# A change to a kernel

A Trainium2 kernel in Tile for eight cores. Each change is traced through the code before it is run; then its result is given, and at the end why.

## The inputs

From the reference program:

~~~python
kernel_name = 'mk_xattn_ffn_d2_seqx_r4_e722a4'
~~~

The reference program's inputs, by name, type and shape, before any split over the cores:

~~~text
x: bfloat16 [4, 512, 512]
ctx_1024: bfloat16 [4, 512, 256]
fside_BxSx2_0: bfloat16 [4, 512, 2]
L0_xattn_Wq: bfloat16 [128, 256]
L0_xattn_bq: bfloat16 [128]
L0_xattn_Wk: bfloat16 [128, 256]
L0_xattn_bk: bfloat16 [128]
L0_ffn_router_weight: bfloat16 [512]
L0_ffn_router_bias: bfloat16 [1]
L0_ffn_w1: bfloat16 [512, 2048]
L0_ffn_b1: bfloat16 [2048]
L0_ffn_w2: bfloat16 [2048, 512]
L0_ffn_b2: bfloat16 [512]
L1_xattn_Wq: bfloat16 [512, 512]
L1_xattn_Wkv: bfloat16 [256, 1024]
L1_xattn_Wout: bfloat16 [512, 512]
L1_xattn_bout: bfloat16 [512]
L1_ffn_weight: bfloat16 [512, 512]
L1_ffn_bias: bfloat16 [512]
~~~

## The kernel

This version passes the check below.

~~~python
import numpy as np
import concourse.bass as bass
from concourse import mybir
from concourse.libnrt import PhysicalAddress, get_dma_mask_from_physical, logical_to_physical_core_id
A = mybir.AluOpType
F = mybir.ActivationFunctionType
AX = mybir.AxisListType
BF = mybir.dt.bfloat16
F32 = mybir.dt.float32
EPS = 1e-5
MAGIC = 12582912.0
GUARD = 0.97 * (60.0 * 4.0) ** 2
def input_shard_spec():
    return {
        "x": (("core_a", "core_b"), "hbm", None),
        "ctx_1024": (("core_a", "core_b"), None, None),
        "fside_BxSx2_0": (("core_a", "core_b"), None, None),
    }
def route_to_rank0(arm, rank):
    base = arm.logical - arm.logical % 8
    dst = logical_to_physical_core_id(base, arm.node_id_4, trn_type="TRN2")
    src = logical_to_physical_core_id(base + rank, arm.node_id_4, trn_type="TRN2")
    return PhysicalAddress.from_phys(dst, node_id=arm.node_id_4), get_dma_mask_from_physical(src, dst)
def kernel(tc, ins, outs):
    nc = tc.nc
    out = outs[0]
    x_in = ins["x"][0]
    ctx_in = ins["ctx_1024"][0]
    pos_in = ins["fside_BxSx2_0"][0]
    bf_np = mybir.dt.np(BF)
    ident_np = np.eye(128, dtype=np.float32).astype(bf_np)
    freqs = 10000.0 ** (-np.arange(4, dtype=np.float64) / 4.0) / (2.0 * np.pi)
    f8 = np.repeat(freqs, 2)
    sgn = np.tile(np.array([-1.0, 1.0]), 4)
    cst = np.zeros((128, 36), np.float32)
    cst[:, 0:16] = np.tile(f8 * sgn, 2)[None]
    cst[:, 16:32] = np.tile(f8, 2)[None]
    for i in range(4):
        cst[:, 32 + i] = (np.arange(128) // 16) % 4 == i
    ident_d = nc.inline_tensor(ident_np, name="ident_c")
    cst_d = nc.inline_tensor(cst, name="cst_c")
    pid = nc.vector.partition_id()
    ENG = mybir.EngineType
    with (
        tc.sbuf_pool(name="sb", bufs=1) as sb,
        tc.sbuf_pool(name="wk", bufs=2) as wk,
        tc.sbuf_pool(name="pt", bufs=3) as ptp,
        tc.psum_pool(name="lg", bufs=2) as lgp,
        tc.psum_pool(name="mm", bufs=3) as mmp,
        tc.psum_pool(name="avp", bufs=1) as avp,
    ):
        def mm_ps(dt=F32):
            return mmp.tile([128, 512] if dt == F32 else [128, 1024], dt, name="mm")
        def lg_ps():
            return lgp.tile([128, 1024], F32, name="lg")
        def vcopy(d, s):
            nc.vector.tensor_copy(d, s)
        def acopy(d, s):
            nc.scalar.copy(d, s)
        cstt = sb.tile([128, 36], F32, name="cstt")
        pos = sb.tile([128, 4, 2], BF, name="pos")
        ident = sb.tile([128, 128], BF, name="ident")
        ctx_sb = sb.tile([128, 4, 256], BF, name="ctx_sb")
        wqk = sb.tile([128, 2, 256], BF, name="wqk")
        bqk = sb.tile([128, 2], BF, name="bqk")
        x_sb = sb.tile([128, 2, 512], BF, name="x_sb")
        wkv = sb.tile([128, 2, 1024], BF, name="wkv")
        w1 = sb.tile([128, 4, 2048], BF, name="w1")
        b1r = sb.tile([16, 128], BF, name="b1r")
        bc = sb.tile([128, 4, 512], BF, name="bc")
        rb = sb.tile([128, 1], BF, name="rb")
        w2 = sb.tile([128, 16, 512], BF, name="w2")
        wq1 = sb.tile([128, 4, 512], BF, name="wq1")
        wl = sb.tile([128, 4, 512], BF, name="wl")
        wout = sb.tile([128, 4, 512], BF, name="wout")
        every = [sb.tile([128, 2, 8, 256], BF, name=f"every{t}") for t in range(2)]
        mine = [sb.tile([128, 512], BF, name=f"mine{t}") for t in range(2)]
        ov = out.rearrange("b (h t p) d -> p t (b h) d", h=2, t=2)
        with (tc.collective(replica_groups=[list(range(8))], shared_outs=[every[0][:], every[1][:]], sems=4) as cc,
              tc.manual_schedule(engines={ENG.PE, ENG.Activation, ENG.SP, ENG.DVE, ENG.Pool})):
            nc.sync.dma_start(out=ctx_sb[:], in_=ctx_in.rearrange("(k p) c -> p k c", p=128))
            nc.scalar.dma_start(out=ident[:], in_=ident_d[:, :])
            nc.scalar.dma_start(out=wqk[:, 1, :], in_=ins["L0_xattn_Wk"][:, :])
            nc.sync.dma_start(out=wqk[:, 0, :], in_=ins["L0_xattn_Wq"][:, :])
            nc.scalar.dma_start(out=pos[:], in_=pos_in.rearrange("(k p) c -> p k c", p=128))
            nc.scalar.dma_start(out=cstt[:], in_=cst_d[:, :])
            nc.scalar.preload_act_table(F.Exp)
            nc.gpsimd.dma_start(out=bqk[:, 1:2], in_=ins["L0_xattn_bk"][:].unsqueeze(1))
            nc.gpsimd.dma_start(out=bqk[:, 0:1], in_=ins["L0_xattn_bq"][:].unsqueeze(1))
            nc.sync.dma_start(out=wkv[:, :, 512:1024], in_=ins["L1_xattn_Wkv"].rearrange("(k p) c -> p k c", p=128)[:, :, 512:1024])
            nc.sync.dma_start(out=x_sb[:], in_=x_in.rearrange("(t p) d -> p t d", p=128))
            nc.sync.dma_start(out=wkv[:, :, 0:512], in_=ins["L1_xattn_Wkv"].rearrange("(k p) c -> p k c", p=128)[:, :, 0:512])
            nc.gpsimd.dma_start(out=b1r[:], in_=ins["L0_ffn_b1"].rearrange("(j p) -> j p", p=128))
            nc.gpsimd.dma_start(out=rb[:], in_=ins["L0_ffn_router_bias"][:].partition_broadcast(128))
            nc.gpsimd.dma_start(out=bc[:, 3, :], in_=ins["L0_ffn_router_weight"][:].partition_broadcast(128))
            for k in range(4):
                nc.sync.dma_start(out=w1[:, k, :], in_=ins["L0_ffn_w1"][k * 128:(k + 1) * 128, :])
            nc.sync.dma_start(out=bc[:, 0, :], in_=ins["L0_ffn_b2"][:].partition_broadcast(128))
            for k in range(4):
                nc.sync.dma_start(out=w2[:, 4 * k:4 * k + 4, :], in_=ins["L0_ffn_w2"][k * 512:(k + 1) * 512, :].rearrange("(k p) c -> p k c", p=128))
            nc.sync.dma_start(out=wq1[:], in_=ins["L1_xattn_Wq"].rearrange("(k p) c -> p k c", p=128))
            nc.sync.dma_start(out=bc[:, 1, :], in_=ins["L1_xattn_bout"][:].partition_broadcast(128))
            nc.sync.dma_start(out=wl[:], in_=ins["L1_ffn_weight"].rearrange("(k p) c -> p k c", p=128))
            nc.sync.dma_start(out=wout[:], in_=ins["L1_xattn_Wout"].rearrange("(k p) c -> p k c", p=128))
            nc.sync.dma_start(out=bc[:, 2, :], in_=ins["L1_ffn_bias"][:].partition_broadcast(128))
            neghalf = sb.tile([128, 1], F32, name="neghalf")
            nc.vector.memset(neghalf[:], -0.5)
            ones_f = sb.tile([128, 128], F32, name="ones_f")
            nc.vector.memset(ones_f[:], 1.0 / (512.0 * 512.0))
            vp = sb.tile([128, 4, 32, 18], BF, name="vp")
            nc.gpsimd.memset(vp[:, :, :, 16:18], 1.0)
            def transpose_to(ps, srcs, o=0):
                for i, s in enumerate(srcs):
                    nc.tensor.transpose(ps[:, o + i * 128:o + (i + 1) * 128], s, ident[:])
            def ln_st(pieces, tag):
                n = len(pieces)
                st = wk.tile([128, n, 6], F32, name="st_" + tag)
                for i, s in enumerate(pieces):
                    nc.vector.bn_stats(st[:, i, :], s)
                return st, tag
            def ln_ag(st, tag):
                mv = wk.tile([128, 2], F32, name="mv_" + tag)
                rs = wk.tile([128, 1], F32, name="rs_" + tag)
                nm = wk.tile([128, 1], F32, name="nm_" + tag)
                nc.vector.bn_aggr(mv[:], st[:])
                nc.vector.tensor_scalar_add(mv[:, 1:2], mv[:, 1:2], EPS)
                nc.gpsimd.tensor_tensor(rs[:], mv[:, 1:2], neghalf[:], op=A.pow)
                return mv, rs, nm
            def ln_s(pieces, tag):
                return ln_ag(*ln_st(pieces, tag))
            def ln_f(mv, rs, nm):
                nc.vector.tensor_scalar(nm[:], mv[:, 0:1], rs[:], -1.0, op0=A.mult, op1=A.mult)
                return rs, nm
            def ln_a(pieces, tag):
                return ln_f(*ln_s(pieces, tag))
            def ln_h(src, rs, nm, h, act=True):
                nc.vector.tensor_scalar(h[:, 0:256], src[:, 0:256], rs[:], nm[:], op0=A.mult, op1=A.add)
                if act:
                    nc.scalar.activation(h[:, 256:512], src[:, 256:512], F.Identity, bias=nm[:], scale=rs[:])
                else:
                    nc.vector.tensor_scalar(h[:, 256:512], src[:, 256:512], rs[:], nm[:], op0=A.mult, op1=A.add)
            def ln_t(h, hT, act=True):
                hTf = hT.rearrange("p a b -> p (a b)")
                if not act:
                    ps = mm_ps(BF)
                    transpose_to(ps, [h[:, i * 128:(i + 1) * 128] for i in range(4)])
                    vcopy(hTf, ps[:, 0:512])
                    return
                for o in range(2):
                    ps = mm_ps(BF)
                    transpose_to(ps, [h[:, (2 * o + i) * 128:(2 * o + i + 1) * 128] for i in range(2)])
                    (acopy if o else vcopy)(hTf[:, 256 * o:256 * o + 256], ps[:, 0:256])
            def ln_b(src, rs, nm, h, hT, act=True):
                ln_h(src, rs, nm, h, act)
                ln_t(h, hT, act)
            ctxT = sb.tile([128, 2, 512], BF, name="ctxT")
            wqkT = sb.tile([128, 4, 128], BF, name="wqkT")
            for j in range(2):
                ps = mm_ps(BF)
                transpose_to(ps, [ctx_sb[:, k, j * 128:(j + 1) * 128] for k in range(4)])
                (vcopy if j == 0 else acopy)(ctxT[:, j, :], ps[:, 0:512])
            wps = mm_ps(BF)
            transpose_to(wps, [wqk[:, 1, j * 128:(j + 1) * 128] for j in range(2)])
            vcopy(wqkT[:, 2:4, :].rearrange("p a b -> p (a b)"), wps[:, 0:256])
            posf = sb.tile([128, 4, 2], F32, name="posf")
            ang = sb.tile([128, 4, 2, 16], F32, name="ang")
            kk = sb.tile([128, 4, 2, 16], F32, name="kk")
            sc = sb.tile([128, 4, 2, 16], BF, name="sc")
            scq = sb.tile([128, 2, 2, 16], BF, name="scq")
            bqkf = sb.tile([128, 2], F32, name="bqkf")
            nc.vector.tensor_copy(bqkf[:], bqk[:])
            h0 = sb.tile([128, 2, 512], BF, name="h0")
            h0T = sb.tile([128, 2, 4, 128], BF, name="h0T")
            qkT = sb.tile([128, 2, 512], BF, name="qkT")
            for i in (1, 0):
                ps = mm_ps()
                for j in range(2):
                    nc.tensor.matmul(ps[:], lhsT=wqkT[:, 2 * i + j, :], rhs=ctxT[:, j, :], start=j == 0, stop=j == 1)
                if i == 1:
                    nc.vector.tensor_scalar(qkT[:, i, :], ps[:], bqkf[:, i:i + 1], None, op0=A.add)
                    wps = mm_ps(BF)
                    transpose_to(wps, [wqk[:, 0, j * 128:(j + 1) * 128] for j in range(2)])
                    acopy(wqkT[:, 0:2, :].rearrange("p a b -> p (a b)"), wps[:, 0:256])
                else:
                    nc.scalar.activation(qkT[:, i, :], ps[:], F.Identity, bias=bqkf[:, i:i + 1])
            kraw = sb.tile([128, 4, 512], BF, name="kraw")
            kro = sb.tile([128, 4, 512], BF, name="kro")
            ksw = sb.tile([128, 4, 512], BF, name="ksw")
            kr = sb.tile([128, 4, 512], BF, name="kr")
            def kv_mm(ps, k, v):
                for j in range(2):
                    nc.tensor.matmul(ps, lhsT=ctxT[:, j, k * 128:(k + 1) * 128], rhs=wkv[:, j, 512 * v:512 * v + 512], start=j == 0, stop=j == 1)
            def v_ev(ps, k, eng):
                (vcopy if eng else acopy)(vp[:, k, :, 0:16], ps.rearrange("p (h e) -> p h e", h=32))
            def k_ev(ps, k):
                nc.scalar.copy(kraw[:, k, :], ps)
            def rope(eng, dst, sw, src, cs):
                n = src.shape[1]
                eng[0].tensor_tensor(dst, src, cs[:, 0, :].unsqueeze(1).to_broadcast([128, n, 16]), op=A.mult)
                s4 = src.rearrange("p h (a b) -> p h a b", b=2)
                w4 = sw.rearrange("p h (a b) -> p h a b", b=2)
                c4 = cs[:, 1, :].rearrange("p (a b) -> p a b", b=2)
                for b in range(2):
                    eng[1].tensor_tensor(w4[:, :, :, b], s4[:, :, :, 1 - b], c4[:, :, b].unsqueeze(1).to_broadcast([128, n, 8]), op=A.mult)
            def k_rope(k):
                v = lambda a: a.rearrange("p (h e) -> p h e", h=32)
                rope((nc.vector, nc.gpsimd), v(kro[:, k, :]), v(ksw[:, k, :]), v(kraw[:, k, :]), sc[:, k])
                nc.vector.tensor_tensor(kro[:, k, :], kro[:, k, :], ksw[:, k, :], op=A.add)
            def k_T(k, eng):
                ps = mm_ps(BF)
                transpose_to(ps, [kro[:, k, c * 128:(c + 1) * 128] for c in range(4)])
                (vcopy if eng else acopy)(kr[:, :, k * 128:(k + 1) * 128], ps[:, 0:512].rearrange("p (c n) -> p c n", c=4))
            attT = sb.tile([128, 4, 512], BF, name="attT")
            en = [lg_ps() for _ in range(2)]
            eps_ = [en[m // 2][:, 512 * (m % 2):512 * (m % 2) + 512] for m in range(4)]
            v0 = mm_ps()
            kv_mm(v0[:], 0, 1)
            en.append(None)
            for m in range(4):
                nc.tensor.matmul(eps_[m], lhsT=qkT[:, 0, m * 128:(m + 1) * 128], rhs=qkT[:, 1, :], start=True, stop=True)
            ats = [sb.tile([128, 512], BF, name=f"at{m}") for m in range(4)]
            nms = [wk.tile([128, 1], F32, name=f"nm{m}") for m in range(4)]
            sms = [wk.tile([128, 1], F32, name=f"sm{m}") for m in range(4)]
            xps = [None, None]
            atp = [None] * 4
            def at_max(m):
                nc.vector.tensor_reduce(nms[m][:], eps_[m], axis=AX.X, op=A.max, negate=True)
            def at_exp(m):
                nc.scalar.activation(ats[m][:], eps_[m], F.Exp, bias=nms[m][:], accum_out=sms[m][:])
            def at_norm(m):
                nc.vector.reciprocal(sms[m][:], sms[m][:])
                nc.vector.tensor_scalar_mul(ats[m][:], ats[m][:], sms[m][:])
            def at_T(m):
                atp[m] = mm_ps(BF)
                transpose_to(atp[m], [ats[m][:, n * 128:(n + 1) * 128] for n in range(4)])
            def at_copy(m, eng):
                (vcopy if eng else acopy)(attT[:, :, m * 128:(m + 1) * 128], atp[m][:, 0:512].rearrange("p (a b) -> p a b", a=4))
            def h0_apply(t):
                nc.vector.tensor_scalar(h0[:, t, :], x_sb[:, t, :], l0[t][1][:], l0[t][2][:], op0=A.mult, op1=A.add)
            def h0_T(t):
                ps = mm_ps(BF)
                transpose_to(ps, [h0[:, t, i * 128:(i + 1) * 128] for i in range(4)])
                acopy(h0T[:, t].rearrange("p a b -> p (a b)"), ps[:, 0:512])
            def x1_id(t):
                xps[t] = avp.tile([128, 512], F32, name="av") if t == 0 else mm_ps()
                nc.tensor.matmul(xps[t][:], lhsT=ident[:], rhs=x_sb[:, t, :], start=True, stop=False, skip_group_check=True)
            def x1_mm(m, t):
                for n in range(4):
                    nc.tensor.matmul(xps[t][:, m * 128:(m + 1) * 128], lhsT=h0T[:, t, n, :], rhs=attT[:, n, m * 128:(m + 1) * 128],
                                     start=False, stop=n == 3, skip_group_check=True)
            b1c = sb.tile([128, 16], F32, name="b1c")
            l0 = [ln_s([x_sb[:, t, :]], "l0") for t in range(2)]
            nc.gpsimd.tensor_copy(posf[:], pos[:])
            for s in range(2):
                nc.gpsimd.tensor_tensor(
                    ang[:, :, s].rearrange("p c (a b) -> p c a b", a=2),
                    cstt[:, 16 - 16 * s:32 - 16 * s].rearrange("p (a b) -> p a b", a=2).unsqueeze(1).to_broadcast([128, 4, 2, 8]),
                    posf[:].unsqueeze(3).to_broadcast([128, 4, 2, 8]), op=A.mult)
            nc.gpsimd.tensor_scalar(ang[:, :, 0, :], ang[:, :, 0, :], 0.25, None, op0=A.add)
            nc.gpsimd.tensor_scalar(kk[:], ang[:], MAGIC, -MAGIC, op0=A.add, op1=A.add)
            nc.gpsimd.tensor_tensor(ang[:], ang[:], kk[:], op=A.subtract)
            at_max(0)
            ln_f(*l0[0])
            h0_apply(0)
            v_ev(v0[:], 0, 0)
            at_exp(0)
            at_max(1)
            h0_T(0)
            at_exp(1)
            bps = mm_ps(BF)
            nc.tensor.transpose(bps[:, 0:16], b1r[:], ident[0:16, 0:16])
            at_norm(0)
            at_max(2)
            at_norm(1)
            x1_id(0)
            at_T(0)
            at_exp(2)
            vps = lg_ps()
            for i in range(2):
                kv_mm(vps[:, 512 * i:512 * i + 512], 1 + i, 1)
            at_max(3)
            nc.vector.tensor_copy(b1c[:], bps[:, 0:16])
            at_copy(0, 0)
            at_T(1)
            at_copy(1, 1)
            ln_f(*l0[1])
            at_exp(3)
            v_ev(vps[:, 0:512], 1, 0)
            h0_apply(1)
            at_norm(2)
            x1_mm(0, 0)
            at_T(2)
            at_copy(2, 0)
            h0_T(1)
            x1_mm(1, 0)
            at_norm(3)
            at_T(3)
            at_copy(3, 1)
            v_ev(vps[:, 512:1024], 2, 0)
            x1_mm(2, 0)
            x1_id(1)
            x1_mm(0, 1)
            x1_mm(1, 1)
            x1_mm(3, 0)
            x1_mm(2, 1)
            x1_mm(3, 1)
            nc.scalar.activation(sc[:], ang[:], F.Sin, scale=2.0 * np.pi * 0.9999998)
            nc.scalar.preload_act_table(F.Gelu_apprx_tanh)
            h1 = sb.tile([128, 2, 512], BF, name="h1")
            h1T = sb.tile([128, 2, 4, 128], BF, name="h1T")
            s1 = sb.tile([128, 2, 512], F32, name="s1")
            sig = sb.tile([128, 2], F32, name="sig")
            st1 = [ln_st([xps[t][:, 0:256], xps[t][:, 256:512]], "l1") for t in range(1)]
            l1 = [ln_ag(*st1[0])]
            st1.append(ln_st([xps[1][:, 0:256], xps[1][:, 256:512]], "l1"))
            kps = lg_ps()
            for i in range(2):
                kv_mm(kps[:, 512 * i:512 * i + 512], i, 0)
            ln_f(*l1[0])
            ln_b(xps[0][:], l1[0][1], l1[0][2], h1[:, 0, :], h1T[:, 0])
            l1.append(ln_ag(*st1[1]))
            k_ev(kps[:, 0:512], 0)
            k_ev(kps[:, 512:1024], 1)
            nc.vector.tensor_copy(scq[:], sc[:, bass.ds((pid & 1) * 2, 2)])
            x2 = sb.tile([128, 2, 512], F32, name="x2")
            x2b = sb.tile([128, 2, 512], BF, name="x2b")
            h2 = sb.tile([128, 2, 512], BF, name="h2")
            h2T = sb.tile([128, 2, 4, 128], BF, name="h2T")
            gT = sb.tile([128, 2, 16, 128], BF, name="gT")
            def ffn1(t, q):
                ps = mm_ps() if q == 2 else lgp.tile([128, 512], F32, name="lg")
                for jj in range(4):
                    f = 4 * q + jj
                    for k in range(4):
                        nc.tensor.matmul(ps[:, jj * 128:jj * 128 + 128], lhsT=w1[:, k, f * 128:(f + 1) * 128], rhs=h1T[:, t, k, :],
                                         start=k == 0, stop=k == 3, skip_group_check=True)
                for jj in range(4):
                    f = 4 * q + jj
                    nc.scalar.activation(gT[:, t, f, :], ps[:, jj * 128:jj * 128 + 128], F.Gelu_apprx_tanh, bias=b1c[:, f:f + 1])
            hbs = [wk.tile([128, 1], F32, name=f"hb{t}") for t in range(2)]
            def router(t):
                sco = wk.tile([128, 1], F32, name="sco")
                junk = wk.tile([128, 512], BF, name="junk")
                nc.vector.scalar_tensor_tensor(junk[:], h1[:, t, :], 1.0, bc[:, 3, :], op0=A.mult, op1=A.mult, accum_out=sco[:])
                nc.vector.tensor_scalar(hbs[t][:], sco[:], rb[:], 0.5, op0=A.add, op1=A.mult)
                nc.scalar.activation(hbs[t][:], hbs[t][:], F.Tanh)
            def resid(t):
                nc.vector.tensor_tensor(s1[:, t, :], xps[t][:], h1[:, t, :], op=A.add)
                nc.vector.tensor_scalar(sig[:, t:t + 1], hbs[t][:], 0.5, 0.5, op0=A.mult, op1=A.add)
                nc.vector.scalar_tensor_tensor(s1[:, t, :], bc[:, 0, :], sig[:, t:t + 1], s1[:, t, :], op0=A.mult, op1=A.add)
            ps2 = {}
            def ffn2_mm(t, hh, f0, f1):
                if f0 == 0:
                    ps2[t, hh] = mm_ps()
                cs = slice(256 * hh, 256 * hh + 256)
                for f in range(f0, f1):
                    nc.tensor.matmul(ps2[t, hh][:, 0:256], lhsT=gT[:, t, f, :], rhs=w2[:, f, cs], start=f == 0, stop=f == 15)
            def ffn2_out(t, hh):
                cs = slice(256 * hh, 256 * hh + 256)
                nc.vector.scalar_tensor_tensor(x2[:, t, cs], ps2[t, hh][:, 0:256], sig[:, t:t + 1], s1[:, t, cs], op0=A.mult, op1=A.add)
            qm = sb.tile([128, 2, 4, 4, 128], BF, name="qm")
            qro = sb.tile([128, 2, 512], BF, name="qro")
            qsw = sb.tile([128, 2, 512], BF, name="qsw")
            absum = sb.tile([128, 4], F32, name="absum")
            abs1 = sb.tile([128, 1], F32, name="abs1")
            wsc = sb.tile([128, 3], F32, name="wsc")
            wg = sb.tile([128, 4, 512], BF, name="wg")
            wn = sb.tile([128, 4, 512], BF, name="wn")
            def tern_a(k):
                nc.vector.tensor_reduce(absum[:, k:k + 1], wl[:, k, :], axis=AX.X, op=A.add, apply_absolute_value=True)
            def tern_b():
                sc_ps = mm_ps()
                nc.vector.tensor_reduce(abs1[:], absum[:], axis=AX.X, op=A.add)
                nc.tensor.matmul(sc_ps[:, 0:1], lhsT=ones_f[:], rhs=abs1[:], start=True, stop=True)
                nc.vector.tensor_scalar(wsc[:, 0:1], sc_ps[:, 0:1], -1.0, None, op0=A.mult)
                nc.vector.tensor_scalar(wsc[:, 1:2], sc_ps[:, 0:1], 1e-10, 0.5, op0=A.add, op1=A.mult)
                nc.vector.tensor_scalar(wsc[:, 2:3], sc_ps[:, 0:1], 1e-10, -0.5, op0=A.add, op1=A.mult)
            def tern_c(k):
                nc.vector.tensor_scalar(wg[:, k, :], wl[:, k, :], wsc[:, 1:2], None, op0=A.is_gt)
                nc.vector.scalar_tensor_tensor(wn[:, k, :], wl[:, k, :], wsc[:, 2:3], wg[:, k, :], op0=A.is_lt, op1=A.subtract)
            attn = sb.tile([128, 2, 512], BF, name="attn")
            aT = sb.tile([128, 2, 4, 128], BF, name="aT")
            qps = {}
            qps = [None, None]
            def q_mm(t, c0, c1):
                if c0 == 0:
                    qps[t] = mm_ps()
                cs = slice(128 * c0, 128 * c1)
                for k in range(4):
                    nc.tensor.matmul(qps[t][:, cs], lhsT=h2T[:, t, k, :], rhs=wq1[:, k, cs], start=k == 0, stop=k == 3, skip_group_check=True)
            def q_rope(t, c0, c1):
                v = lambda a: a[:, 128 * c0:128 * c1].rearrange("p (h e) -> p h e", e=16)
                rope((nc.vector, nc.vector), v(qro[:, t, :]), v(qsw[:, t, :]), v(qps[t][:]), scq[:, t])
                cs = slice(128 * c0, 128 * c1)
                nc.vector.tensor_tensor(qro[:, t, cs], qro[:, t, cs], qsw[:, t, cs], op=A.add)
            def q_T(t, c, both=False):
                ps = mm_ps(BF)
                transpose_to(ps, [qro[:, t, c * 128:(c + 1) * 128]])
                for i in range(4):
                    m = cstt[:, 32 + i:33 + i]
                    if both and i % 2:
                        nc.scalar.mul(qm[:, t, c, i, :], ps[:, 0:128], m)
                    else:
                        nc.vector.tensor_scalar_mul(qm[:, t, c, i, :], ps[:, 0:128], m)
            router(0)
            ffn1(0, 0)
            ln_f(*l1[1])
            ln_h(xps[1][:], l1[1][1], l1[1][2], h1[:, 1, :])
            ffn1(0, 1)
            ln_t(h1[:, 1, :], h1T[:, 1])
            k_rope(0)
            router(1)
            resid(0)
            ffn1(0, 2)
            resid(1)
            ffn1(0, 3)
            k_rope(1)
            def k_new(k):
                ps = mm_ps()
                kv_mm(ps[:], k, 0)
                k_ev(ps[:], k)
            k_new(2)
            tern_a(0)
            ffn2_mm(0, 0, 0, 16)
            ffn2_out(0, 0)
            k_new(3)
            k_rope(2)
            ffn2_mm(0, 1, 0, 16)
            tern_a(1)
            ffn2_out(0, 1)
            l2 = ln_s([x2[:, 0, 0:256], x2[:, 0, 256:512]], "l2")
            ps = mm_ps()
            kv_mm(ps[:], 3, 1)
            v_ev(ps[:], 3, 0)
            k_T(0, 1)
            ffn1(1, 0)
            ln_f(*l2)
            ln_h(x2[:, 0, :], l2[1], l2[2], h2[:, 0, :])
            k_rope(3)
            k_T(1, 1)
            ffn1(1, 1)
            ln_t(h2[:, 0, :], h2T[:, 0])
            tern_a(2)
            tern_a(3)
            ffn1(1, 2)
            q_mm(0, 0, 1)
            k_T(2, 1)
            q_rope(0, 0, 1)
            ffn1(1, 3)
            q_T(0, 0)
            nc.scalar.preload_act_table(F.Exp)
            nc.gpsimd.tensor_tensor(x2b[:, 0, :], x2[:, 0, :], bc[:, 1, :], op=A.add)
            k_T(3, 1)
            q_mm(0, 1, 4)
            q_rope(0, 1, 4)
            units = [(t, c, kc) for t in range(2) for c in range(4) for kc in range(4)]
            lgs = {}
            avs = {}
            pTs = {}
            def logits(u):
                t, c, kc = units[u]
                lg = lg_ps()
                for g in range(2):
                    nc.tensor.matmul(lg[:, 512 * g:512 * g + 512], lhsT=kr[64 * g:64 * g + 64, c, kc * 128:(kc + 1) * 128],
                                     rhs=qm[64 * g:64 * g + 64, t, c, :, :].rearrange("p i n -> p (i n)"), start=True, stop=True)
                lgs[u] = lg
            def expo(u):
                pT = ptp.tile([128, 8, 128], BF, name="pT")
                nc.scalar.activation(pT[:].rearrange("p a b -> p (a b)"), lgs[u][:], F.Exp, scale=0.25)
                pTs[u] = pT
            def av_mm(u):
                t, c, kc = units[u]
                if kc == 0:
                    avs[t, c] = avp.tile([128, 8, 64], F32, name="av")
                av = avs[t, c]
                for hl in range(8):
                    nc.tensor.matmul(av[:, hl, 0:17], lhsT=pTs[u][:, hl, :], rhs=vp[:, kc, 8 * c + hl, 0:17],
                                     start=kc == 0 and hl == 0, stop=kc == 3, skip_group_check=True)
                if kc == 3:
                    rden = wk.tile([128, 8], F32, name="rden")
                    nc.vector.reciprocal(rden[:], av[:, :, 16])
                    nc.vector.tensor_tensor(attn[:, t, c * 128:(c + 1) * 128].rearrange("p (h e) -> p h e", h=8), av[:, :, 0:16],
                                            rden[:].unsqueeze(2).to_broadcast([128, 8, 16]), op=A.mult)
            def a_T(t, cs):
                ps = mm_ps(BF)
                transpose_to(ps, [attn[:, t, c * 128:(c + 1) * 128] for c in cs])
                vcopy(aT[:, t, cs[0]:cs[-1] + 1, :].rearrange("p a b -> p (a b)"), ps[:, 0:128 * len(cs)])
            wT = sb.tile([128, 4, 512], BF, name="wT")
            def tern_d(i):
                ps = mm_ps(BF)
                transpose_to(ps, [wn[:, o, i * 128:(i + 1) * 128] for o in range(4)])
                vcopy(wT[:, i, :], ps[:, 0:512])
            sqk = sb.tile([128, 512], F32, name="sqk")
            sqq = sb.tile([128, 512], F32, name="sqq")
            n2k = sb.tile([128, 4], F32, name="n2k")
            n2 = sb.tile([128, 2], BF, name="n2")
            g1 = sb.tile([1, 2], F32, name="g1")
            safe = [sb.tile([1, 1], mybir.dt.int32, name=f"safe{t}") for t in range(2)]
            n2s = sb.tile([128, 32], F32, name="n2s")
            def guard_sq(dst, src):
                nc.gpsimd.tensor_tensor(dst[:], src, src, op=A.mult)
            def guard_max(dst, sq):
                nc.vector.tensor_reduce(n2s[:], sq[:].rearrange("p (h e) -> p h e", e=16), axis=AX.X, op=A.add)
                nc.vector.tensor_reduce(dst, n2s[:], axis=AX.X, op=A.max)
            def guard_k(k):
                guard_sq(sqk, kro[:, k, :])
                guard_max(n2k[:, k:k + 1], sqk)
            def guard_q(t):
                guard_sq(sqq, qro[:, t, :])
                guard_max(n2[:, 1:2], sqq)
                if t == 0:
                    nc.vector.tensor_reduce(n2[:, 0:1], n2k[:], axis=AX.X, op=A.max)
            def guard_f(t):
                ps = mm_ps(BF)
                for i in range(2):
                    nc.tensor.transpose(ps[0:1, i * 128:(i + 1) * 128], n2[:, i:i + 1], ident[:])
                nc.vector.tensor_reduce(g1[:], ps[0:1, 0:256].rearrange("p (a n) -> p a n", a=2), axis=AX.X, op=A.max)
                nc.vector.tensor_tensor(g1[:, 0:1], g1[:, 0:1], g1[:, 1:2], op=A.mult)
                nc.vector.tensor_scalar(safe[t][:], g1[:, 0:1], GUARD, None, op0=A.is_le)
            def fallback(t):
                ok = nc.values_load(safe[t][0:1, 0:1], engines={ENG.PE, ENG.Activation, ENG.DVE}, min_val=0, max_val=1,
                                    skip_runtime_bounds_check_because="it is the result of a comparison, 0 or 1")
                with tc.If(ok < 1):
                    for c in range(4):
                        for hl in range(8):
                            g, i = hl // 4, hl % 4
                            lg = mm_ps()
                            nc.tensor.matmul(lg[:], lhsT=qm[64 * g:64 * g + 64, t, c, i, :], rhs=kr[64 * g:64 * g + 64, c, :], start=True, stop=True)
                            nm = wk.tile([128, 1], F32, name="fnm")
                            p = wk.tile([128, 512], BF, name="fp")
                            pT = wk.tile([128, 4, 128], BF, name="fpT")
                            nc.vector.tensor_reduce(nm[:], lg[:], axis=AX.X, op=A.max)
                            nc.vector.tensor_scalar(nm[:], nm[:], -0.25, None, op0=A.mult)
                            nc.scalar.activation(p[:], lg[:], F.Exp, bias=nm[:], scale=0.25)
                            tp = mm_ps(BF)
                            transpose_to(tp, [p[:, k * 128:(k + 1) * 128] for k in range(4)])
                            vcopy(pT[:].rearrange("p a b -> p (a b)"), tp[:, 0:512])
                            av = mm_ps()
                            for k in range(4):
                                nc.tensor.matmul(av[:, 0:17], lhsT=pT[:, k, :], rhs=vp[:, k, 8 * c + hl, 0:17], start=k == 0, stop=k == 3)
                            rd = wk.tile([128, 1], F32, name="frd")
                            nc.vector.reciprocal(rd[:], av[:, 16:17])
                            o = 128 * c + 16 * hl
                            nc.vector.tensor_scalar_mul(attn[:, t, o:o + 16], av[:, 0:16], rd[:])
                    tp = mm_ps(BF)
                    transpose_to(tp, [attn[:, t, c * 128:(c + 1) * 128] for c in range(4)])
                    vcopy(aT[:, t].rearrange("p a b -> p (a b)"), tp[:, 0:512])
                    out_all(t)
            x3b = sb.tile([128, 2, 512], F32, name="x3b")
            h3 = sb.tile([128, 2, 512], BF, name="h3")
            h3T = sb.tile([128, 2, 4, 128], BF, name="h3T")
            ops = {}
            def out_mm(t, cs):
                if t not in ops:
                    ops[t] = mm_ps()
                    nc.tensor.matmul(ops[t][:], lhsT=ident[:], rhs=x2b[:, t, :], start=True, stop=False)
                for c in cs:
                    nc.tensor.matmul(ops[t][:], lhsT=aT[:, t, c, :], rhs=wout[:, c, :], start=False, stop=c == 3)
            def out_all(t):
                nc.tensor.matmul(ops[t][:], lhsT=ident[:], rhs=x2b[:, t, :], start=True, stop=False)
                for c in range(4):
                    nc.tensor.matmul(ops[t][:], lhsT=aT[:, t, c, :], rhs=wout[:, c, :], start=False, stop=c == 3)
            l3 = {}
            def tail_ln(t):
                l3[t] = ln_s([ops[t][:]], "l3")
            def tail_h(t, act):
                ln_f(*l3[t])
                ln_h(ops[t][:], l3[t][1], l3[t][2], h3[:, t, :], act)
            def tail_T(t, act):
                ln_t(h3[:, t, :], h3T[:, t], act)
            def x3_bias(t):
                nc.vector.tensor_tensor(x3b[:, t, :], ops[t][:], bc[:, 2, :], op=A.add)
            fps = {}
            def fin_mm(t, hh):
                fps[t, hh] = mm_ps()
                cs = slice(256 * hh, 256 * hh + 256)
                for i in range(4):
                    nc.tensor.matmul(fps[t, hh][:, 0:256], lhsT=h3T[:, t, i, :], rhs=wT[:, i, cs], start=i == 0, stop=i == 3)
                nc.vector.scalar_tensor_tensor(mine[t][:, cs], fps[t, hh][:, 0:256], wsc[:, 0:1], x3b[:, t, cs], op0=A.mult, op1=A.add)
            def gather(t):
                for arm in tc.SwitchCoreId([mybir.EngineType.Pool, mybir.EngineType.SP]):
                    rank = arm.logical % 8
                    dst, mask = route_to_rank0(arm, rank)
                    for hh in range(2):
                        cs = slice(256 * hh, 256 * hh + 256)
                        sem = cc.sems[2 * t + hh]
                        if rank:
                            cc.remote_dma(every[t][:, hh, rank, :], mine[t][:, cs], remote_sem=sem,
                                          pid=dst.pnc, routing_id=dst.rid, dma_engine_mask=mask)
                        else:
                            if hh == 0:
                                cc.wait_entry_barrier(synchronizes=[every[t][:]])
                            total = sum(bin(route_to_rank0(arm, r)[1]).count("1") for r in range(1, 8))
                            nc.sync.dma_start(out=ov[:, t, 0, cs], in_=mine[t][:, cs])
                            cc.wait_inc(sem, total, acquire=[every[t][:, hh]])
                            nc.sync.dma_start(out=ov[:, t, 1:8, cs], in_=every[t][:, hh, 1:8, :])
            L = lambda f, *a: (lambda: f(*a))
            l2b = {}
            def ln2_a():
                l2b[1] = ln_s([x2[:, 1, 0:256], x2[:, 1, 256:512]], "l2")
            def ln2_c():
                ln_t(h2[:, 1, :], h2T[:, 1], False)
            def ln2_b():
                ln_f(*l2b[1])
                ln_h(x2[:, 1, :], l2b[1][1], l2b[1][2], h2[:, 1, :], False)
                nc.gpsimd.tensor_tensor(x2b[:, 1, :], x2[:, 1, :], bc[:, 1, :], op=A.add)
            def tern_h(i, a):
                if a == 0:
                    tps[i] = mm_ps(BF)
                transpose_to(tps[i], [wn[:, o, i * 128:(i + 1) * 128] for o in (2 * a, 2 * a + 1)], 256 * a)
                if a == 1:
                    vcopy(wT[:, i, :], tps[i][:, 0:512])
            tps = {}
            fill = {
                0: [L(q_T, 0, 1), L(ffn2_mm, 1, 0, 8, 12)],
                1: [L(ffn2_mm, 1, 0, 12, 16), L(ffn2_out, 1, 0)],
                2: [L(ffn2_mm, 1, 1, 0, 5)],
                3: [L(ffn2_mm, 1, 1, 5, 10), L(q_T, 0, 2)],
                4: [L(ffn2_mm, 1, 1, 10, 16), L(ffn2_out, 1, 1), L(ln2_a)],
                5: [L(tern_b), L(guard_k, 0)],
                6: [L(ln2_b)],
                7: [L(q_T, 0, 3), L(guard_k, 1)],
                8: [L(ln2_c)],
                9: [L(a_T, 0, [0]), L(guard_k, 2)],
                10: [L(q_mm, 1, 0, 1), L(q_mm, 1, 1, 2), L(q_rope, 1, 0, 1)],
                11: [L(q_mm, 1, 2, 4), L(q_rope, 1, 1, 4)],
                12: [L(q_T, 1, 0), L(guard_k, 3)],
                13: [L(q_T, 1, 1)],
                14: [L(a_T, 0, [1, 2]), L(guard_q, 0)],
                15: [L(tern_c, 0)],
                16: [L(q_T, 1, 2)],
                17: [L(a_T, 0, [3]), L(tern_c, 1)],
                18: [L(out_mm, 0, [0]), L(guard_f, 0)],
                19: [L(out_mm, 0, [1, 2]), L(tern_c, 2)],
                20: [L(out_mm, 0, [3]), L(fallback, 0), L(tail_ln, 0), L(tern_c, 3)],
                21: [L(tern_h, 0, 0), L(tern_h, 0, 1)],
                22: [L(guard_q, 1), L(tail_h, 0, False), L(q_T, 1, 3)],
                23: [L(tern_h, 1, 0), L(tern_h, 1, 1)],
                24: [L(tern_h, 2, 0), L(tern_h, 2, 1)],
                25: [L(tail_T, 0, False), L(x3_bias, 0)],
                26: [L(guard_f, 1), L(tern_h, 3, 0), L(tern_h, 3, 1)],
                27: [L(fin_mm, 0, 0)],
                28: [L(fin_mm, 0, 1), L(gather, 0)],
                29: [L(a_T, 1, [0, 1, 2])],
                30: [L(out_mm, 1, [0, 1])],
                31: [L(out_mm, 1, [2])],
            }
            n = len(units)
            logits(0)
            ffn2_mm(1, 0, 0, 4)
            logits(1)
            ffn2_mm(1, 0, 4, 8)
            for u in range(n):
                expo(u)
                if u + 2 < n:
                    logits(u + 2)
                av_mm(u)
                for f in fill.get(u, []):
                    f()
            a_T(1, [3])
            out_mm(1, [3])
            fallback(1)
            tail_ln(1)
            tail_h(1, True)
            tail_T(1, True)
            x3_bias(1)
            fin_mm(1, 0)
            fin_mm(1, 1)
            gather(1)
~~~

## The check

Each version is built for the chip and then run in the instruction-level simulator with its race detector on. The run must end, and the outputs must be finite and agree with the reference within bounds. A version can fail by a data race, a semaphore race, a deadlock, NaN or inf, wrong values, a read of memory that it has not written, or a refusal by the build. The simulator fills memory that was never written with NaN and refuses most reads of bytes that still belong to an earlier tile. Tile gives a tile its slot at its first write; tiles of one tag take their slots in the order in which the code first writes them, while other ready work may be reordered; a deadlock over slots is found when the kernel is built. The race detector takes semaphore waits and drains, with what follows from them, as order. Queue order serves between TensorE's matmuls and transposes, except in the row-tile case below; on another engine it does not order a compute instruction's write after an earlier compute instruction's read, whatever the distance. It also counts as data races, when nothing orders them, two engines on one PSUM bank and 32-partition quadrant, reads included; two matmuls from different row tiles of one tiling mode into one bank and quadrant; and two Pool instructions in which different Q7 cores both read or both write the same 16 partitions, the cores being counted from each operand's start partition. A wait on an engine's compute instruction covers its earlier compute instructions. Most reads of SBUF or PSUM bytes last written under another tensor's name are refused, padding included.

## Change 1, to the kernel above

~~~diff
--- before.py
+++ after.py
@@ -517,15 +517,24 @@
                 nc.vector.tensor_reduce(g1[:], ps[0:1, 0:256].rearrange("p (a n) -> p a n", a=2), axis=AX.X, op=A.max)
                 nc.vector.tensor_tensor(g1[:, 0:1], g1[:, 0:1], g1[:, 1:2], op=A.mult)
                 nc.vector.tensor_scalar(safe[t][:], g1[:, 0:1], GUARD, None, op0=A.is_le)
+            oks = {}
+            def guard_l(t):
+                oks[t] = nc.values_load(safe[t][0:1, 0:1], min_val=0, max_val=1,
+                                        skip_runtime_bounds_check_because="it is the result of a comparison, 0 or 1")
             def fallback(t):
-                ok = nc.values_load(safe[t][0:1, 0:1], engines={ENG.PE, ENG.Activation, ENG.DVE}, min_val=0, max_val=1,
-                                    skip_runtime_bounds_check_because="it is the result of a comparison, 0 or 1")
-                with tc.If(ok < 1):
-                    for c in range(4):
+                with tc.If(oks[t] < 1):
+                    with tc.For_i(0, 4) as c:
+                        kc = wk.tile([128, 512], BF, name="fkc")
+                        qc = wk.tile([128, 4, 128], BF, name="fqc")
+                        vc = wk.tile([128, 4, 8, 18], BF, name="fvc")
+                        ac = wk.tile([128, 128], BF, name="fac")
+                        vcopy(kc[:].unsqueeze(1), kr[:, bass.ds(c, 1), :])
+                        vcopy(qc[:].unsqueeze(1), qm[:, t, bass.ds(c, 1), :, :])
+                        vcopy(vc[:], vp[:, :, bass.ds(c * 8, 8), :])
                         for hl in range(8):
                             g, i = hl // 4, hl % 4
                             lg = mm_ps()
-                            nc.tensor.matmul(lg[:], lhsT=qm[64 * g:64 * g + 64, t, c, i, :], rhs=kr[64 * g:64 * g + 64, c, :], start=True, stop=True)
+                            nc.tensor.matmul(lg[:], lhsT=qc[64 * g:64 * g + 64, i, :], rhs=kc[64 * g:64 * g + 64, :], start=True, stop=True)
                             nm = wk.tile([128, 1], F32, name="fnm")
                             p = wk.tile([128, 512], BF, name="fp")
                             pT = wk.tile([128, 4, 128], BF, name="fpT")
@@ -537,29 +546,29 @@
                             vcopy(pT[:].rearrange("p a b -> p (a b)"), tp[:, 0:512])
                             av = mm_ps()
                             for k in range(4):
-                                nc.tensor.matmul(av[:, 0:17], lhsT=pT[:, k, :], rhs=vp[:, k, 8 * c + hl, 0:17], start=k == 0, stop=k == 3)
+                                nc.tensor.matmul(av[:, 0:17], lhsT=pT[:, k, :], rhs=vc[:, k, hl, 0:17], start=k == 0, stop=k == 3)
                             rd = wk.tile([128, 1], F32, name="frd")
                             nc.vector.reciprocal(rd[:], av[:, 16:17])
-                            o = 128 * c + 16 * hl
-                            nc.vector.tensor_scalar_mul(attn[:, t, o:o + 16], av[:, 0:16], rd[:])
+                            nc.vector.tensor_scalar_mul(ac[:, 16 * hl:16 * hl + 16], av[:, 0:16], rd[:])
+                        vcopy(attn[:, t, bass.ds(c * 128, 128)], ac[:])
                     tp = mm_ps(BF)
                     transpose_to(tp, [attn[:, t, c * 128:(c + 1) * 128] for c in range(4)])
                     vcopy(aT[:, t].rearrange("p a b -> p (a b)"), tp[:, 0:512])
-                    out_all(t)
+                    out_start(t)
             x3b = sb.tile([128, 2, 512], F32, name="x3b")
             h3 = sb.tile([128, 2, 512], BF, name="h3")
             h3T = sb.tile([128, 2, 4, 128], BF, name="h3T")
             ops = {}
+            def out_start(t):
+                nc.tensor.matmul(ops[t][:], lhsT=ident[:], rhs=x2b[:, t, :], start=True, stop=False, skip_group_check=True)
+                for c in range(3):
+                    nc.tensor.matmul(ops[t][:], lhsT=aT[:, t, c, :], rhs=wout[:, c, :], start=False, stop=False, skip_group_check=True)
             def out_mm(t, cs):
                 if t not in ops:
                     ops[t] = mm_ps()
-                    nc.tensor.matmul(ops[t][:], lhsT=ident[:], rhs=x2b[:, t, :], start=True, stop=False)
+                    nc.tensor.matmul(ops[t][:], lhsT=ident[:], rhs=x2b[:, t, :], start=True, stop=False, skip_group_check=True)
                 for c in cs:
-                    nc.tensor.matmul(ops[t][:], lhsT=aT[:, t, c, :], rhs=wout[:, c, :], start=False, stop=c == 3)
-            def out_all(t):
-                nc.tensor.matmul(ops[t][:], lhsT=ident[:], rhs=x2b[:, t, :], start=True, stop=False)
-                for c in range(4):
-                    nc.tensor.matmul(ops[t][:], lhsT=aT[:, t, c, :], rhs=wout[:, c, :], start=False, stop=c == 3)
+                    nc.tensor.matmul(ops[t][:], lhsT=aT[:, t, c, :], rhs=wout[:, c, :], start=False, stop=c == 3, skip_group_check=True)
             l3 = {}
             def tail_ln(t):
                 l3[t] = ln_s([ops[t][:]], "l3")
@@ -628,11 +637,11 @@
                 13: [L(q_T, 1, 1)],
                 14: [L(a_T, 0, [1, 2]), L(guard_q, 0)],
                 15: [L(tern_c, 0)],
-                16: [L(q_T, 1, 2)],
+                16: [L(q_T, 1, 2), L(guard_f, 0)],
                 17: [L(a_T, 0, [3]), L(tern_c, 1)],
-                18: [L(out_mm, 0, [0]), L(guard_f, 0)],
+                18: [L(out_mm, 0, [0]), L(guard_l, 0)],
                 19: [L(out_mm, 0, [1, 2]), L(tern_c, 2)],
-                20: [L(out_mm, 0, [3]), L(fallback, 0), L(tail_ln, 0), L(tern_c, 3)],
+                20: [L(fallback, 0), L(out_mm, 0, [3]), L(tail_ln, 0), L(tern_c, 3)],
                 21: [L(tern_h, 0, 0), L(tern_h, 0, 1)],
                 22: [L(guard_q, 1), L(tail_h, 0, False), L(q_T, 1, 3)],
                 23: [L(tern_h, 1, 0), L(tern_h, 1, 1)],
@@ -640,7 +649,7 @@
                 25: [L(tail_T, 0, False), L(x3_bias, 0)],
                 26: [L(guard_f, 1), L(tern_h, 3, 0), L(tern_h, 3, 1)],
                 27: [L(fin_mm, 0, 0)],
-                28: [L(fin_mm, 0, 1), L(gather, 0)],
+                28: [L(fin_mm, 0, 1), L(gather, 0), L(guard_l, 1)],
                 29: [L(a_T, 1, [0, 1, 2])],
                 30: [L(out_mm, 1, [0, 1])],
                 31: [L(out_mm, 1, [2])],
@@ -658,8 +667,8 @@
                 for f in fill.get(u, []):
                     f()
             a_T(1, [3])
+            fallback(1)
             out_mm(1, [3])
-            fallback(1)
             tail_ln(1)
             tail_h(1, True)
             tail_T(1, True)
~~~

### Trace

1. The diff, in order.
 - `guard_l(t)` is new: `values_load` of `safe[t]` with no engine list, stored in `oks[t]`.
 - `fallback` now tests `oks[t] < 1`. Its `range(4)` loop becomes `tc.For_i(0, 4)`. New `wk` tiles `fkc`, `fqc`, `fvc`, `fac`; the first three are filled by `vcopy` through `bass.ds`.
 - The av matmul reads `vc`. The normalised result goes to `ac`, then to `attn` at a register offset.
 - `out_all` becomes `out_start` (identity plus chunks 0 to 2), and `skip_group_check=True` is added in `out_mm`.
 - `guard_f(0)` moves from fill 18 to 16, `guard_l(0)` sits at 18, and `fallback(0)` precedes `out_mm(0, [3])` in 20.
 - `guard_l(1)` is added at 28, and `fallback(1)` moves before `out_mm(1, [3])`.

2. Is `safe[0]` ready at the new places? `guard_k(3)` is at 12 and `guard_q(0)` at 14, which writes `n2[:, 1:2]` and, for t = 0, `n2[:, 0:1]`. `guard_f(0)` at 16 transposes both columns and writes `safe[0]`. `guard_l(0)` at 18 reads it. For t = 1, `guard_q(1)` at 22 rewrites `n2[:, 1:2]` after the reads at 16; column 0 stays. `guard_f(1)` is at 26, `guard_l(1)` at 28. Each producer is traced before its reader, so Tile records the dependencies.

3. Does `oks` exist when used? Key 0 is set at 18 and used at 20; key 1 is set at 28 and used after unit 31. `out_start` is defined before any call to `fallback`. No name is missing.

4. Shapes of the new operands. `kc[:].unsqueeze(1)` is [128, 1, 512], as is `kr[:, bass.ds(c, 1), :]`. `qc` unsqueezed is [128, 1, 4, 128], as is `qm[:, t, bass.ds(c, 1), :, :]`. `vc` is [128, 4, 8, 18], against `vp[:, :, bass.ds(c * 8, 8), :]`. At c = 0 the heads are 0 to 7, at c = 2 they are 16 to 23, at c = 3 they are 24 to 31 of 32. The `attn` columns at c = 3 are 384 to 511 of 512. All are SBUF bf16 operands of a VectorE copy stepping along the free dimension, so partitions still come from dim 0 alone, as the Trainium skill's SBUF page requires.

5. Are all bytes written before they are read? `vp` has 16:18 from the memset and 0:16 from four `v_ev` calls, all before unit 0. `kr` has four `k_T` calls before unit 0. `qm[:, 0, c]` is written before the loop and at units 0, 3 and 7; `qm[:, 1, c]` at 12, 13, 16 and 22. `ac` receives eight slices of 16 columns, covering 128, before its copy. `vc[:, k, hl, 0:17]` equals the old `vp[:, k, 8*c+hl, 0:17]`. The mapping holds.

6. Is the sum in `ops[t]` right on both paths? Not taken: identity and chunks 0 to 2 come from `out_mm`, then chunk 3 with `stop=True`. Taken: `out_start` issues identity with `start=True`, which clears the bank's bits as the Trainium skill's PSUM page says of `first_mm`, then adds chunks 0 to 2 from the new `aT`; chunk 3 follows outside. `aT[:, 0, 3]` was written at 17 and is rewritten inside the block. For t = 1, `a_T(1, [3])` precedes the block. Five terms arise either way. The group is left open across the block, and the new flag on every matmul of it turns off the simulator's group check.

7. Do the `mm` slots (3) suffice? `ops[0]` is first written at 18 and last read by `x3_bias(0)` at 25. Inside the block `lg`, `tp`, `av` rotate through the two others: `lg` is released by the activation, `tp` by the copy, `av` by the multiply. The same holds for `ops[1]`, since `fps` of t = 0 has been read at 28. The earlier `guard_f(0)` tile at 16 is reduced on VectorE at once, before `ops[0]` exists. No cycle arises. PSUM counts are unchanged: lg 2×2 + mm 3 + av 1 = 8 banks.

8. Does SBUF hold four more double-buffered tags? Added: 1024 + 1024 + 1152 + 256 = 3456, twice 6912 bytes. The `sb` tiles before `neghalf` total 77552 with padding; the later ones 108480; together 186032. `wk` before is about 1024 in small tiles plus `junk`, `fp`, `fpT` at 1024 each: 4096, twice 8192. `pt` is 3 × 2048 = 6144. The sum is 200368, with the change 207280. The limit is about 208 KiB, leaving about 5,600 bytes. It fits.

9. Can a loop barrier hang inside the block? By default a dynamic loop's back edge is an all-engine barrier, as here, so all five engines must take the same branch. The old load named only PE, Activation and DVE; the new one names none, and so covers every engine with the same word. SP and Pool therefore enter and leave with the rest.

10. Does adding SP to the second branch make a cross-core cycle? On rank 0, SP in `gather(0)` waits with `cc.wait_inc` for the other ranks. Those send `mine[0]` from their own `gather(0)`, before their `guard_l(1)` and `fallback(1)`. Nothing in the first gather depends on a later branch. SP on rank 0 then loads `safe[1]`, written at 26 independently. The order is acyclic, if slower.

11. Does a new access race? In the block, `vcopy` into `attn` and the transposes after the loop share a tile, and Tile tracks that, as it does `aT` before `out_mm` chunk 3. The bank of `ops[0]` is written by TensorE alone until `tail_ln`, which follows chunk 3. The two row tiles g = 0 and 1 write separate `lg` tiles, with a reader between slot uses.

12. Weighing: the riskiest access is the open accumulation in `ops[t]` crossing the branch, closed by `start=True` in `out_start` and chunk 3 outside. The unsettled part is the loop nested in the branch, closed as far as printed by the load on all engines; the space margin is small but positive. The forecast is that the version passes.

Verdict before the run: it passes the check (chance of passing: 73 in 100).

### Result

The version deadlocked.

~~~text
concourse.bass_interp.DeadlockException: Deadlock detected!
Tile mm_1258 (needed by I-1239, BassTileLoopBlock from kernel.py::526) is waiting for a slot of tag 'mm' (without tag= or offset=, a tile's tag is its name) of pool 'mm' (bufs=3); only 1 of that tag's slots is held (by mm_1194), but this control-flow block can't start until as many are free as its body uses.
If the tiles on a line above must be live at the same time, raise bufs= for their tag or give some of them another tag.
Core 0 deadlocked waiting for tile slot mm_1258 (space=PSUM, bytes=262144, tag=Some("mm_mm_109")) in instruction I-1239
Core 0, ins I-1436, InstMatmult from kernel.py::114 deadlocked waiting for instruction I-1434, InstTensorCopy from kernel.py::57 to complete in instruction I-1436
Core 0, ins I-1436, InstMatmult from kernel.py::114 deadlocked waiting for instruction I-1239, BassTileLoopBlock from kernel.py::526 to start in instruction I-1436
Core 0, ins I-1436, InstMatmult from kernel.py::114 deadlocked waiting for instruction I-1427, InstMatmult from kernel.py::549 to start in instruction I-1436
Core 0, ins I-1437, InstMatmult from kernel.py::114 deadlocked waiting for instruction I-1434, InstTensorCopy from kernel.py::57 to complete in instruction I-1437
Core 0, ins I-1437, InstMatmult from kernel.py::114 deadlocked waiting for instruction I-1436, InstMatmult from kernel.py::114 to start in instruction I-1437
Core 0, ins I-1437, InstMatmult from kernel.py::114 deadlocked waiting for instruction I-1427, InstMatmult from kernel.py::549 to start in instruction I-1437
Core 0, ins I-1438, InstMatmult from kernel.py::114 deadlocked waiting for instruction I-1437, InstMatmult from kernel.py::114 to start in instruction I-1438
Core 0, ins I-1438, InstMatmult from 
~~~

## Trying a fix

The message says that the loop block I-1239 waits to place `mm_1258` under tag `mm`, bufs=3, while one slot is held, by `mm_1194`, and that the block starts only when as many slots are free as its body uses. The holder is likely the open sum `ops[t]`, first written before the branch and needed after it. Two are then free, so the body must count three: each head asks for `lg`, `tp` and `av`, 24 tiles in a body that never touches `ops[t]`. The line `with tc.For_i(0, 4) as c:` set this off by making that body its own block. Step 7 counted live tiles only. A repair can cap the body at two `mm` tiles. The `lg` and `av` pools are no help in fill 20, where later units hold them. Both calls of `fallback` share the patched body; the cut tail names only followers of the loop.

~~~diff
--- before.py
+++ after.py
@@ -532,7 +532,8 @@
                         vcopy(qc[:].unsqueeze(1), qm[:, t, bass.ds(c, 1), :, :])
                         vcopy(vc[:], vp[:, :, bass.ds(c * 8, 8), :])
+                        lg = mm_ps()
+                        tp = mm_ps(BF)
                         for hl in range(8):
                             g, i = hl // 4, hl % 4
-                            lg = mm_ps()
                             nc.tensor.matmul(lg[:], lhsT=qc[64 * g:64 * g + 64, i, :], rhs=kc[64 * g:64 * g + 64, :], start=True, stop=True)
                             nm = wk.tile([128, 1], F32, name="fnm")
@@ -542,8 +543,7 @@
                             nc.vector.tensor_scalar(nm[:], nm[:], -0.25, None, op0=A.mult)
                             nc.scalar.activation(p[:], lg[:], F.Exp, bias=nm[:], scale=0.25)
-                            tp = mm_ps(BF)
                             transpose_to(tp, [p[:, k * 128:(k + 1) * 128] for k in range(4)])
                             vcopy(pT[:].rearrange("p a b -> p (a b)"), tp[:, 0:512])
-                            av = mm_ps()
+                            av = lg
                             for k in range(4):
                                 nc.tensor.matmul(av[:, 0:17], lhsT=pT[:, k, :], rhs=vc[:, k, hl, 0:17], start=k == 0, stop=k == 3)
~~~

The loop body now creates two `mm` tiles per iteration, so with `ops[t]` held the three slots suffice. `av` overwrites `lg` only after the exponential has read it, and the next head waits for the multiply that reads `av`, which also orders the two row tiles on that bank. PSUM stays at 8 banks and SBUF is unchanged. The remaining risk is a second fault of the nested loop or of its register offsets, hidden until now. Chance of passing: 77 in 100.

The patched version passed the check.

The run confirms that a loop body with two `mm` tiles gets its slots; the patched version was not run on a chip. The patch cures the fault for the check. It gives up overlap of one head's `lg` with the previous head's `av`. Both calls share the body. Of the cut message, "names only followers of the loop" guesses at left-out lines.

## Why change 1 failed

The rule comes from the message: a control-flow block starts only once as many slots of a tag are free as its body uses, so slots that could serve in turn do not help it. The sum `ops[t]` cannot give its slot up first, because chunk 3 and its readers stand behind the loop. Before the change `for c in range(4)` was unrolled inside the If, and no nested loop block asked for slots.

On a chip. The build stops while the instructions are being ordered, so no program exists and nothing reaches a chip.

The trace in hindsight. Step 7 went wrong: "Inside the block `lg`, `tp`, `av` rotate through the two others", closed with "No cycle arises". It assumed without checking that tile-by-tile rotation, which served the unrolled Python loop, also holds in a `For_i` body.

The printed code gave every number for a recount at the new block. The reservation rule itself comes from the message; the check's statement that a deadlock over slots is found when the kernel is built was a reason to make that recount.

Step 9 did visit the nested loop, but tested only whether every engine takes the branch, not its tiles. Step 12 then called the loop closed by that load, as far as printed, and ranked the accumulation as riskiest.

In step 8, the first group of `sb` tiles comes to 77568 with padding, not 77552, so the margin is about 5,500 bytes. That conclusion stands. Step 10 misplaces a wait: `cc.wait_inc` only declares the count and holds no engine, and it is the later SP DMA reading `every[t][:, hh, 1:8, :]` that waits for it. Its conclusion, that the order is acyclic, is not touched by this. The patched version passed with the loop, the load on all engines and the open accumulation kept.

To carry over. When an unrolled loop becomes a `For_i`, count for each pool tag the slots its body uses (at most `bufs`) plus the tiles held across the loop that its body never touches, and compare that sum with `bufs`; rotation that worked unrolled need not satisfy a block that wants its slots free before it starts.
